# A change to a kernel

A Trainium2 kernel in raw Bass. Each change is traced through the code before it is run; then its result is given, and at the end why.

## The inputs

The reference program's inputs, by name, type and shape:

~~~text
L0_attn_x: float32 [16, 512, 128]
L0_attn_sf_w: float32 [128, 128]
L0_attn_sf_b: float32 [128]
L0_attn_mask: float32 [128, 128]
L0_attn_wq: float32 [128, 128]
L0_attn_bq: float32 [128]
L0_attn_wk: float32 [128, 128]
L0_attn_bk: float32 [128]
L0_attn_wv: float32 [128, 128]
L0_attn_bv: float32 [128]
L0_attn_wo: float32 [128, 128]
L0_attn_bo: float32 [128]
L0_attn_ff1_w: float32 [512, 128]
L0_attn_ff1_b: float32 [512]
L0_attn_ff2_w: float32 [128, 512]
L0_attn_ff2_b: float32 [128]
L0_attn_g1: float32 [128]
L0_attn_b1: float32 [128]
L0_attn_g2: float32 [128]
L0_attn_b2: float32 [128]
L0_attn_g3: float32 [128]
L0_attn_b3: float32 [128]
L0_ffn_wg: float32 [32, 128]
L0_ffn_w1: float32 [32, 128, 128]
L0_ffn_w2: float32 [32, 128, 128]
L0_ffn_w3: float32 [32, 128, 128]
L0_ffn_sw1: float32 [128, 128]
L0_ffn_sw2: float32 [128, 128]
L0_ffn_sw3: float32 [128, 128]
~~~

## The kernel

This version passes the check below. Parts that the changes do not touch are left out, as marked.

~~~python
from contextlib import ExitStack
import concourse.bass as bass
from concourse import mybir
FP32 = mybir.dt.float32
BF16 = mybir.dt.bfloat16
I32 = mybir.dt.int32
U32 = mybir.dt.uint32
ALU = mybir.AluOpType
ACT = mybir.ActivationFunctionType
AX = mybir.AxisListType.X
P = 128
NB, SEQ, D = 16, 512, 128
TILES = SEQ // P
NH, DH = 16, 8
FFC = 4
NE, TOPK, GROUPS, TOPG = 32, 4, 8, 4
GE = NE // GROUPS
NTOK = NB * SEQ
CAP = int(1.25 * NTOK * TOPK / NE)
CT = CAP // P
W_AT, ID_AT, SUM_AT = D, D + NE, D + NE + 1
ROW = D + NE + 2
SLOTS = 20
PARTS_Q = (0, 1, 2, 0, 1, 0)
PARTS_K = (0, 0, 0, 1, 1, 2)
NS = len(PARTS_Q)
SIDES, NH2, DEPTH_S = 2, NH // 2, 8
DIAGONAL, WIDE, REST = (0, 2), (1, 3), 4
LN_EPS, SUM_EPS = 1e-5, 1e-9
PE_AT = {"t1": -17, "sf": -15, "t2": -10, "q": -9, "k": -7, "v": 1, "pv": (5, 6, 7, 7), "by_token": 9, "ct": 28, "wo": 29, "t3": 35, "ff1": (36, 37, 38, 39), "ff2": (41, 42, 43, 44), "t4": 52, "logits": 54, "counts": 66}
# ... lines 31 to 36 stand in the diff
    def __init__(self, r, k, copies=2):
        self.r, self.k, self.copies = r, k, copies
        self.n = copies * r + k
        self.par = k % copies
        self.half = r + k // copies
    def shift(self, by):
        return Batch(self.r, self.k + by, self.copies)
    def live(self):
        return not isinstance(self.n, int) or 0 <= self.n < NB
def after(engine, semaphore, value):
# ... lines 47 to 55 stand in the diff
def run_sequences(iteration):
    for b in range(-2, NB + 4):
        iteration(Batch(0, b))
def build(nc, x, sfT, maskT, wqT, wkT, wvT, woT, ff1T, ff2T, sf_b, bq, bk, bv, bo, ff1_b, ff2_b,
          g1, b1, g2, b2, g3, b3, wgT, w1, w2, w3, sw1, sw2, sw3, out):
    x_v = x.rearrange("b (t p) d -> b p t d", p=P)
    out_v = out.rearrange("b (p t) d -> b p t d", p=P)
    slots = nc.dram_tensor("slots", [NE * NTOK, ROW], FP32, kind="Internal").ap()
    slots_v = slots.rearrange("(e n p) r -> e p n r", e=NE, p=P)[:, :, 0:CT, :]
    x2 = nc.dram_tensor("x2", [NTOK, D], FP32, kind="Internal").ap()
    x2_v = x2.rearrange("(b t p) d -> b p t d", p=P, t=TILES)
    y4 = nc.dram_tensor("y4", [NTOK * (TOPK + NE - 1) + CAP, D], FP32, kind="Internal").ap()
    y4_half = y4[0:NTOK * TOPK, :].rearrange("(h p c) d -> h p c d", p=P, c=TILES * TOPK // 2)
    y4_planes = y4[0:NTOK * TOPK, :].rearrange("(k b p t) d -> k p b t d", k=TOPK, b=NB, p=P)
    x2_rows = x2.rearrange("(b p t) d -> b p t d", p=P, t=TILES)
    xT = nc.dram_tensor("xT", [NB, D, SEQ], FP32, kind="Internal").ap()
    with ExitStack() as ctx:
        place = ctx
        def sb(name, shape, dt=FP32):
            return place.enter_context(nc.sbuf_tensor(name, shape, dt))
        def pair(name, shape, dt=FP32):
            return [sb(f"{name}_{i}", shape, dt) for i in range(2)]
        def sem(name):
            return ctx.enter_context(nc.semaphore(name))
# ... lines 80 to 82 left out
        WG = sb("WG", [P, NE])
# ... lines 84 to 92 left out
        IOTA_I = sb("IOTA_I", [P, NE], I32)
        IOTA_E = sb("IOTA_E", [P, NE])
# ... lines 95 to 97 left out
        ROWS = pair("ROWS", [P, TILES, ROW])
        X2T = sb("X2T", [P, SEQ])
        LG, ML = sb("LG", [P, TILES, NE]), sb("ML", [P, TILES, NE])
# ... lines 101 to 104 left out
        MR = sb("MR", [P, TILES, NE])
        SEL = sb("SEL", [P, TILES + 1, NE], BF16)
        EXWM, ZW = sb("EXWM", [P, 2, TILES, NE]), sb("ZW", [P, 2, TILES])
        EX, WM = EXWM[:, 0, :, :], EXWM[:, 1, :, :]
        PB = sb("PB", [P, TILES, NE])
        CARRY = sb("CARRY", [P, NE])
        D8 = sb("D8", [P, TILES, 8])
        IDX = pair("IDX", [P, TILES, TOPK], I32)
        seq_scope = ExitStack()
        place = seq_scope
# ... lines 115 to 138 left out
        LA = ctx.enter_context(nc.psum_tensor("LA", [P, 512], FP32))
# ... lines 140 to 144 left out
        rows_sent = [sem("rows_sent0"), sem("rows_sent1")]
        last_sent = [sem(f"last_sent{i}") for i in range(TOPK)]
# ... lines 147 to 150 left out
        setup_pool, setup_dve, setup_act = sem("setup_pool"), sem("setup_dve"), sem("setup_act")
        stacks_zeroed, sfw_ready, qk_weights = sem("stacks_zeroed"), sem("sfw_ready"), sem("qk_weights")
        dve_slots = sem("dve_slots")
# ... lines 154 to 176 left out
        (x2_ready, t4_done, x2T_ready, logits_done, lg_ready, nrmax_ready, ex_ready, sel_ready, counts_done,
         pos_ready, row_ready, id_ready, idx_ready) = (sem(n) for n in (
            "x2_ready", "t4_done", "x2T_ready", "logits_done", "lg_ready", "nrmax_ready", "ex_ready", "sel_ready",
            "counts_done", "pos_ready", "row_ready", "id_ready", "idx_ready"))
# ... lines 181 to 193 left out
        SETUP_POOL, SETUP_DVE = 16, 7
        BANDS = ((0, TILES), (TILES, 2 * TILES), (2 * TILES, CT))
        STACKED = 16 * 2 * NS
        SENT = 16 * TILES * TOPK
        seq_scope.close()
        place = ctx
# ... lines 200 to 204 left out
        TAKEN, RANK, IDS = ring("TAKEN", [P, CT, NE], FP32, 2), ring("RANK", [P, CT], FP32, 2), ring("IDS", [P, CT], I32)
# ... lines 206 to 231 left out
        for e in range(NE):
            CHUNKS += [(e, 0, 4), (e, 4, 4), (e, 8, 2), (SHARED, 2 * (e % 2), 2)]
        PER = len(CHUNKS) // NE
# ... lines 235 to 238 left out
        H3_BANK, OUT_BANK = [LA[:, :], LB[:, :]], [LC[:, :], O[:, :]]
# ... lines 240 to 242 left out
        def _(sp):
# ... lines 244 to 250 left out
            def iteration(b):
                c, e, nxt = b.shift(1), b.shift(-2), b.shift(2)
                if nxt.live() and not (isinstance(nxt.n, int) and nxt.n == 0):
                    after(sp, x_used, nxt.n - 1)
                    sp.dma_start(X[nxt.par][:, :, :], x_v[bass.ds(nxt.n, 1)].rearrange("o p t d -> (o p) t d")
                                 ).then_inc(x_in[nxt.par], 16)
                if c.live():
                    after(sp, sc_ready, SLOTS * (c.n - 1))
                    if c.n < 2:
                        sp.wait_ge(stacks_zeroed, 2 * (c.n + 1))
                    for part in range(3):
                        for stack, parts, order, ready in (
# ... lines 263 to 265 left out
                            for at in range(NS):
                                if order[at] == part:
                                    sp.dma_start(
                                        stack[c.par][at:P:DEPTH_S, :, :],
                                        parts[part][:, :].rearrange_multi_partition(
                                            "(g h) t -> g h t", g=SIDES * DH).to_physical()
                                    ).then_inc(stack_in[c.par], 16)
                if e.live():
                    sp.wait_ge(x2_ready, e.n + 1)
                    sp.dma_start(x2_v[bass.ds(e.n, 1)].rearrange("o p t d -> (o p) t d"),
                                 ROWS[e.par][:, :, 0:D]).then_inc(x2_stored[e.par], 16)
# ... lines 277 to 288 left out
            sp.wait_ge(rows_sent[0], SENT * (NB // 2))
            sp.wait_ge(rows_sent[1], SENT * (NB // 2 - 1))
            for e in range(NE):
                q = e % DEEP
                after(sp, out_saved, (e - DEEP) * PER + 3)
                if e < TOPK:
                    sp.wait_ge(last_sent[TOPK - 1 - e], 16 * TILES)
# ... lines 296 to 306 left out
            for rank, tile, landed in ((3, YA, ya_in), (2, YB, yb_in), (1, YA, ya_in)):
                experts_written(NE - 1 - rank)
# ... lines 309 to 313 left out
            experts_written(NE - 1)
# ... lines 315 to 323 left out
        def _(pool):
            nc.gpsimd.memset(IDENT[:, :], 0.0).then_inc(setup_pool, 1)
            nc.gpsimd.memset(CAUSAL[:, :], 1.0).then_inc(setup_pool, 1)
            nc.gpsimd.memset(EARLIER[:, :], 1.0).then_inc(setup_pool, 1)
            nc.gpsimd.memset(NEGHALF[:, :], -0.5).then_inc(setup_pool, 1)
            nc.gpsimd.memset(EPS[:, :], LN_EPS).then_inc(setup_pool, 1)
            nc.gpsimd.memset(ZERO[:, :], 0.0).then_inc(setup_pool, 1)
            nc.gpsimd.memset(STEP[:, :], float(SEQ)).then_inc(setup_pool, 1)
            nc.gpsimd.iota(IOTA_I[:, :], pattern=[[1, NE]], base=0, channel_multiplier=0).then_inc(setup_pool, 1)
            nc.gpsimd.iota(TOK_I[:, :], pattern=[[P, CT]], base=0, channel_multiplier=1).then_inc(setup_pool, 1)
            pool.wait_ge(setup_pool, 9)
            nc.gpsimd.affine_select(out=IDENT[:, :], in_=IDENT[:, :], compare_op=ALU.not_equal, fill=1.0, base=0,
                                    pattern=[[-1, P]], channel_multiplier=1).then_inc(setup_pool, 1)
            causal2 = CAUSAL[:, :].rearrange("p (a q) -> p a q", a=2)
            nc.gpsimd.affine_select(out=causal2, in_=causal2, compare_op=ALU.is_ge, fill=0.0, base=0,
                                    pattern=[[0, 2], [1, P]], channel_multiplier=-1).then_inc(setup_pool, 1)
            nc.gpsimd.affine_select(out=EARLIER[:, :], in_=EARLIER[:, :], compare_op=ALU.is_ge, fill=0.0, base=0,
                                    pattern=[[1, P]], channel_multiplier=-1).then_inc(setup_pool, 1)
            nc.gpsimd.tensor_copy(IOTA_E[:, :], IOTA_I[:, :]).then_inc(setup_pool, 1)
            nc.gpsimd.tensor_copy(TOK[:, :], TOK_I[:, :]).then_inc(setup_pool, 1)
            pool.wait_ge(setup_pool, 14)
            nc.gpsimd.affine_select(out=EARLIER[:, :], in_=EARLIER[:, :], compare_op=ALU.not_equal, fill=TAKEN_MARK, base=0,
                                    pattern=[[-1, P]], channel_multiplier=1).then_inc(setup_pool, 1)
            nc.gpsimd.tensor_scalar(CARRY[:, :], IOTA_E[:, :], float(NTOK), None, ALU.mult).then_inc(setup_pool, 1)
            def rstd(i, b):
                pool.wait_ge(aggr_done[i], b.n + 1)
                nc.gpsimd.tensor_tensor(VE[i][:, :], MV[i][:, :, 1], EPS[:, :], ALU.add).then_inc(eps_added[i], 1)
# ... lines 351 to 353 left out
            def row_bc(vec):
                return vec[:, :].unsqueeze(1).to_broadcast([P, TILES, D])
            def scatter(f, at):
                k, tile = TOPK - 1 - at // TILES, at % TILES
                sent = last_sent[k] if f.n == NB - 1 else rows_sent[f.par]
                if at == 0:
                    pool.wait_ge(idx_ready, f.n + 1)
                    pool.wait_ge(row_ready, f.n + 1)
                    pool.wait_ge(id_ready, f.n + 1)
                    nc.gpsimd.tensor_tensor(TOK[:, 0:TILES], TOK[:, 0:TILES], STEP[:, :], ALU.add
                                            ).then_inc(tok_next, 1)
                    if f.n < len(BANDS):
                        pool.wait_ge(filled[f.n], 16 * NE)
                pool.indirect_dma_start(
                    out=slots[:, :], out_offset=bass.IndirectOffsetOnAxis(ap=IDX[f.par][:, tile, k:k + 1], axis=0),
                    in_=ROWS[f.par][:, tile, :], in_offset=None,
                ).then_inc(sent, 16)
            def iteration(b):
                for s in range(SLOTS):
                    if c := due(b, s, POOL_AT["rstd0"]):
                        rstd(0, c)
                    if c := due(b, s, POOL_AT["xsf"]):
                        if c.n == 0:
                            pool.wait_ge(first_in, FIRST_IN)
                        pool.wait_ge(x_in[c.par], 16 * (c.half + 1))
                        after(pool, x_used, c.n)
                        nc.gpsimd.tensor_tensor(X1[:, :, :], X[c.par][:, :, :], row_bc(SFB), ALU.add
                                                ).then_inc(xsf_ready, 1)
                    if c := due(b, s, POOL_AT["rstd1"]):
                        rstd(1, c)
                    if c := due(b, s, POOL_AT["x1b"]):
# ... lines 385 to 388 left out
                        nc.gpsimd.tensor_tensor(X1B[c.par][:, :, :], X1[:, :, :], row_bc(BO), ALU.add)
                    if c := due(b, s, POOL_AT["xfb"]):
                        after(pool, xs_ready, c.n - 1)
                        nc.gpsimd.tensor_tensor(XFB[c.par][:, :, :], X[c.par][:, :, :], row_bc(FF2B), ALU.add
                                                ).then_inc(x_used, 1)
                    if c := due(b, s, POOL_AT["q_less2"]):
                        pool.wait_ge(q2_ready, c.n + 1)
                        nc.gpsimd.tensor_tensor(QP[2][:, :], QF[:, :], QP[1][:, :], ALU.subtract
                                                ).then_inc(q3_ready, 1)
                    if c := due(b, s, POOL_AT["k_less2"]):
                        pool.wait_ge(k2_ready, c.n + 1)
                        nc.gpsimd.tensor_tensor(KP[2][:, :], KF[:, :], KP[1][:, :], ALU.subtract
                                                ).then_inc(k3_ready, 1)
                    if d := due(b, s, POOL_AT["rstd2"]):
                        rstd(2, d)
                    if d := due(b, s, POOL_AT["xs"]):
                        pool.wait_ge(xm_ready, d.n + 1)
                        after(pool, x2_ready, d.n)
                        nc.gpsimd.tensor_tensor(XS[:, :, :], XM[:, :, :], XFB[d.par][:, :, :], ALU.add
# ... lines 408 to 414 stand in the diff
                            pool.wait_ge(rows_sent[p.par], SENT * (p.half + 1))
# ... lines 416 to 422 stand in the diff
            for k, (e, tile0, n) in enumerate(CHUNKS):
                if e == SHARED:
                    continue
                q = e % DEEP
                if tile0 == 0:
                    pool.wait_ge(ids_ready, e + 1)
                pool.wait_ge(out_saved, k + 1)
                for tile in range(tile0, tile0 + n):
                    pool.indirect_dma_start(
                        out=y4[:, :], out_offset=bass.IndirectOffsetOnAxis(ap=IDS[q][:, tile:tile + 1], axis=0),
                        in_=OUTB[q][:, tile, :], in_offset=None,
                    ).then_inc(scattered[q], 16)
            def rstd(a):
                q = a % SUMS
                pool.wait_ge(faggr_done, a + 1)
                nc.gpsimd.tensor_tensor(FVE[q][:, :], FMV[q][:, :, 1], EPS[:, :], ALU.add).then_inc(feps_added, 1)
# ... lines 439 to 441 left out
            for b in range(BY_DVE.stop, NB):
                pool.wait_ge(ya_in[b // 4], 32)
                pool.wait_ge(zx_added, NB + b + 1)
                nc.gpsimd.tensor_tensor(ZX[:, b, :, :], ZX[:, b, :, :], YA[:, b, :, :], ALU.add).then_inc(far_added, 1)
# ... lines 446 to 448 left out
        def _(dve):
            ticks = [0]
            nc.vector.memset(QS[0][:, :, :], 0.0).then_inc(stacks_zeroed, 1)
            nc.vector.memset(KS[0][:, :, :], 0.0).then_inc(stacks_zeroed, 1)
            def set_up(n, s):
                if (n, s) == (-2, 18):
                    dve.wait_ge(first_in, FIRST_IN)
                    nc.vector.tensor_tensor(SFW[:, :], SFT[:, :], MASKT[:, :], ALU.mult).then_inc(sfw_ready, 1)
                if (n, s) == (-1, 1):
                    dve.wait_ge(qkv_in, QKV_IN)
                    for i, weight in enumerate((WQ, WK)):
                        nc.vector.tensor_scalar(weight[:, :].rearrange("p (i d h) -> p i d h", i=SIDES, d=DH),
                                                H1[:, i, 0:D].rearrange("p (d h i) -> p i d h", d=DH, i=SIDES),
                                                (DH ** -0.5, 1.0)[i], None, ALU.mult).then_inc(qk_weights, 1)
# ... lines 463 to 465 left out
                if (n, s) == (-1, 13):
# ... lines 467 to 470 left out
                    nc.vector.memset(SEL[:, :, :], 0.0).then_inc(setup_dve, 1)
                    nc.vector.memset(FILL[:, :, :], 0.0).then_inc(stacks_zeroed, 1)
                if (n, s) == (-1, 18):
                    dve.wait_ge(stacks_zeroed, 5)
                    dve.wait_ge(setup_pool, SETUP_POOL)
                    nc.vector.memset(FILL[:, :, SUM_AT], 1.0).then_inc(setup_dve, 1)
                    nc.vector.tensor_scalar(FILL[:, :, ID_AT], TOK[:, :], float(TOPK * NTOK), None, ALU.add
# ... lines 478 to 486 left out
            def normalise(i, dst, src, b):
                dve.wait_ge(rstd_ready[i], b.n + 1)
                for t in range(TILES):
                    last = nc.vector.tensor_scalar(dst[:, t, 0:D], src[:, t, :], MV[i][:, t, 0:1],
                                                   RSTD[i][:, t:t + 1], ALU.subtract, ALU.mult)
# ... lines 492 to 494 left out
            def mask_group(b, s):
# ... lines 496 to 499 left out
                dve.wait_ge(sc_ready, SLOTS * b.n + s + 1)
                if j == 0:
                    after(dve, pv_done, 4 * b.n + hg - 1)
                for side in range(SIDES):
                    last = nc.vector.scalar_tensor_tensor(
                        out=att_diagonal(hg, side, h),
                        in0=SC[:, 2 * (s % 2) + side, :].rearrange("p (k q) -> p k q", k=TILES),
                        scalar=0.0, in1=CAUSAL[:, 0:P].unsqueeze(1).to_broadcast([P, TILES, P]),
                        op0=ALU.max, op1=ALU.mult)
                last.then_inc(relu_dve, 1)
            def context(b, hg, step):
                lc = LC[:, :].rearrange("p (t h r) -> p t h r", t=TILES, h=4)
                if step == 0:
                    dve.wait_ge(ot_done, 4 * b.n + hg + 1)
                    return nc.vector.tensor_scalar(DEN[:, :, :], lc[:, :, :, DH], SUM_EPS, None, ALU.add)
                if step == 1:
                    return nc.vector.reciprocal(RDEN[:, :, :], DEN[:, :, :])
                dst = CTX[:, :, 4 * DH * hg:4 * DH * (hg + 1)].rearrange("p t (h c) -> p t h c", h=4)
                if hg == 0:
                    after(dve, ct_done, b.n)
                nc.vector.tensor_tensor(dst, lc[:, :, :, 0:DH],
# ... lines 521 to 526 stand in the diff
                        mask_group(b, s)
                    after(dve, dve_slots, ticks[0])
                    last, owed = None, False
                    for step, name in ((1, "rden"), (2, "ctx")):
# ... lines 531 to 545 stand in the diff
                        last = stats(0, X[c.par])
                    if c := due(b, s, DVE_AT["norm0"]):
                        after(dve, t2_done, c.n)
                        normalise(0, NORM[0], X[c.par], c).then_inc(n1_ready, 1)
                        owed, last = owed or last is not None, None
                    if c := due(b, s, DVE_AT["x1"]):
                        dve.wait_ge(sf_done, c.n + 1)
                        dve.wait_ge(xsf_ready, c.n + 1)
                        nc.vector.tensor_tensor(X1[:, :, :], tiles(LA), X1[:, :, :], ALU.add
                                                       ).then_inc(x1_ready, 1)
                        owed, last = owed or last is not None, None
                    if c := due(b, s, DVE_AT["stats1"]):
                        dve.wait_ge(x1_ready, c.n + 1)
                        last = stats(1, X1)
                    if c := due(b, s, DVE_AT["norm1"]):
                        dve.wait_ge(t1_done, c.n + 1)
                        normalise(1, NORM[1], X1, c).then_inc(n2_ready, 1)
                        owed, last = owed or last is not None, None
                    if d := due(b, s, DVE_AT["norm2"]):
                        after(dve, t3_done, d.n)
                        normalise(2, NORM[2], XM, d).then_inc(n3_ready, 1)
                        owed, last = owed or last is not None, None
                    if c := due(b, s, DVE_AT["q_rest"]):
                        dve.wait_ge(q01_ready, c.n + 1)
                        after(dve, q3_ready, c.n)
                        nc.vector.scalar_tensor_tensor(out=QF[:, :], in0=LA[:, :], scalar=BQS[:, :], in1=QP[0][:, :],
                                                       op0=ALU.add, op1=ALU.subtract).then_inc(qr_ready, 1)
                        owed, last = owed or last is not None, None
                    if c := due(b, s, DVE_AT["k_rest"]):
                        dve.wait_ge(k01_ready, c.n + 1)
                        after(dve, k3_ready, c.n)
                        nc.vector.scalar_tensor_tensor(out=KF[:, :], in0=LA[:, :], scalar=BK[:, :], in1=KP[0][:, :],
                                                       op0=ALU.add, op1=ALU.subtract).then_inc(kr_ready, 1)
                        owed, last = owed or last is not None, None
                    if c := due(b, s, DVE_AT["v_out"]):
# ... lines 581 to 584 left out
                        nc.vector.tensor_tensor(
                            VONE[c.par][:, :, :, 0:DH], LA[:, :].rearrange("p (t h c) -> p t h c", t=TILES, h=NH),
                            BV[:, :].rearrange("p (h c) -> p h c", h=NH).unsqueeze(1).to_broadcast(
                                [P, TILES, NH, DH]), ALU.add).then_inc(v_ready, 1)
                        owed, last = owed or last is not None, None
                    if d := due(b, s, DVE_AT["xm"]):
# ... lines 591 to 593 left out
                        nc.vector.tensor_tensor(XM[:, :, :], tiles(LB), X1B[d.par][:, :, :], ALU.add
                                                       ).then_inc(xm_ready, 1)
                        owed, last = owed or last is not None, None
                    if d := due(b, s, DVE_AT["stats2"]):
                        dve.wait_ge(xm_ready, d.n + 1)
                        last = stats(2, XM)
                    if d := due(b, s, DVE_AT["xf"]):
                        dve.wait_ge(ff2_done, d.n + 1)
                        dve.wait_ge(xs_ready, d.n + 1)
                        nc.vector.tensor_tensor(XS[:, :, :], tiles(LB), XS[:, :, :], ALU.add
                                                       ).then_inc(xf_ready, 1)
                        owed, last = owed or last is not None, None
                    if e := due(b, s, DVE_AT["stats3"]):
                        dve.wait_ge(xf_ready, e.n + 1)
                        last = stats(3, XS)
                    if e := due(b, s, DVE_AT["norm3"]):
                        after(dve, rows_sent[e.par], SENT * e.half)
                        after(dve, x2_stored[e.par], 16 * e.half)
                        normalise(3, ROWS[e.par], XS, e).then_inc(x2_ready, 1)
                        owed, last = owed or last is not None, None
                    if e := due(b, s, DVE_AT["lg"]):
                        dve.wait_ge(logits_done, e.n + 1)
                        after(dve, ex_ready, e.n)
                        nc.vector.tensor_copy(LG[:, :, :], LB[:, 0:TILES * NE].rearrange(
                            "p (t e) -> p t e", t=TILES)).then_inc(lg_ready, 1)
                        owed, last = owed or last is not None, None
                    if e := due(b, s, DVE_AT["group_max"]):
                        dve.wait_ge(lg_ready, e.n + 1)
                        nc.vector.tensor_reduce(GM[:, :, :], LG[:, :, :].rearrange(
                            "p t (g m) -> p (t g) m", g=GROUPS), AX, ALU.max)
                        last = nc.vector.tensor_reduce(RMAX[:, :], LG[:, :, :], AX, ALU.max)
                    if e := due(b, s, DVE_AT["group_top"]):
                        for t in range(TILES):
                            last_max = nc.vector.max(GM8[:, t, :], GM[:, t, :])
                        last_max.then_inc(dve_slots, 1)
                        ticks[0] += 1
                        after(dve, ex_ready, e.n)
                        nc.vector.tensor_scalar(NRMAX[:, :], RMAX[:, :], -1.0, None, ALU.mult).then_inc(nrmax_ready, 1)
                        owed, last = True, None
                    if e := due(b, s, DVE_AT["group_four"]):
                        after(dve, dve_slots, ticks[0])
                        last = nc.vector.memset(GM8[:, :, TOPG:8], OUT_OF_REACH)
                    if e := due(b, s, DVE_AT["group_mark"]):
                        for t in range(TILES):
                            last = nc.vector.match_replace(GR[:, t, :], GM8[:, t, :], GM[:, t, :], OUT_OF_REACH)
                    if e := due(b, s, DVE_AT["group_left"]):
                        last = nc.vector.tensor_scalar(KG[:, :, :], GR[:, :, :], OUT_OF_REACH, -1e30, ALU.is_lt, ALU.mult)
                    if e := due(b, s, DVE_AT["masked"]):
                        last = nc.vector.tensor_tensor(
                            ML[:, :, :].rearrange("p t (g m) -> p (t g) m", g=GROUPS),
                            KG[:, :, :].rearrange("p t g -> p (t g)").unsqueeze(2).to_broadcast([P, TILES * GROUPS, GE]),
                            LG[:, :, :].rearrange("p t (g m) -> p (t g) m", g=GROUPS), ALU.add)
                    if e := due(b, s, DVE_AT["top"]):
                        for t in range(TILES):
                            last = nc.vector.max(M8[:, t, :], ML[:, t, :])
                    if e := due(b, s, DVE_AT["top_four"]):
                        last = nc.vector.memset(M8[:, :, TOPK:8], OUT_OF_REACH)
# ... lines 651 to 685 stand in the diff
                            owed, last = owed or last is not None, None
                    if last is None and owed:
                        last = nc.vector.memset(TICK[:, :], 0.0)
                    if last is not None:
                        last.then_inc(dve_slots, 1)
                        ticks[0] += 1
                    set_up(b.n, s)
            run_sequences(iteration)
            def destinations(e):
                q, r, later = e % DEEP, e % 2, NE - 1 - e
                dve.wait_ge(list_in[q], LISTED * (e // DEEP + 1))
                after(dve, scattered[q], SCATTERED * (e // DEEP))
                nc.vector.reciprocal(RSUM[r][:, :], LIST[q][:, :, SUM_AT]).then_inc(rsum_ready, 1)
                dve.wait_ge(rsum_ready, e + 1)
                nc.vector.scalar_tensor_tensor(out=WT[q][:, :], in0=LIST[q][:, :, W_AT + e], scalar=-1.0,
                                               in1=RSUM[r][:, :], op0=ALU.mult, op1=ALU.mult).then_inc(wt_ready, 1)
# ... lines 702 to 704 left out
                nc.vector.tensor_scalar(TAKEN[r][:, :, 0:later], LIST[q][:, :, W_AT + e + 1:W_AT + NE], 0.0, None,
                                        ALU.is_le).then_inc(taken_ready, 1)
                dve.wait_ge(taken_ready, e + 1)
                nc.vector.tensor_reduce(RANK[r][:, :], TAKEN[r][:, :, 0:later], AX, ALU.add).then_inc(rank_ready, 1)
                dve.wait_ge(rank_ready, e + 1)
                nc.vector.scalar_tensor_tensor(out=IDS[q][:, :], in0=RANK[r][:, :], scalar=float(NTOK),
                                               in1=LIST[q][:, :, ID_AT], op0=ALU.mult, op1=ALU.add
                                               ).then_inc(ids_ready, 1)
            def save(k):
# ... lines 714 to 716 left out
                if e == SHARED:
                    p = k // (2 * PER)
                    dve.wait_ge(shared_in[p % 2], 32 * (p // 2 + 1))
                    nc.vector.tensor_tensor(ZX[:, p, tile0:tile0 + n, :], src, X2B[p % 2][:, tile0:tile0 + n, :],
                                            ALU.add).then_inc(out_saved, 1)
                else:
                    dve.wait_ge(wt_ready, e + 1)
                    nc.vector.tensor_tensor(
                        OUTB[e % DEEP][:, tile0:tile0 + n, :], src,
                        WT[e % DEEP][:, tile0:tile0 + n].unsqueeze(2).to_broadcast([P, n, D]), ALU.mult
                    ).then_inc(out_saved, 1)
            for k, (e, tile0, n) in enumerate(CHUNKS):
# ... lines 729 to 732 left out
                nc.vector.tensor_tensor(HT[k % 2][:, 0:n * P], SH[k % 2][:, 0:n * P], H3_BANK[k % 2][:, 0:n * P],
                                        ALU.mult).then_inc(ht_ready, 1)
# ... lines 735 to 738 left out
            for j in range(2 * NB):
# ... lines 740 to 742 left out
                nc.vector.tensor_tensor(ZX[:, b, :, :], SUM_BANK[j % SUMS].rearrange("p (t d) -> p t d", t=TILES),
                                        ZX[:, b, :, :], ALU.add).then_inc(zx_added, 1)
            for b in BY_DVE:
                dve.wait_ge(ya_in[b // 4], 32)
                dve.wait_ge(zx_added, NB + b + 1)
                nc.vector.tensor_tensor(ZX[:, b, :, :], ZX[:, b, :, :], YA[:, b, :, :], ALU.add).then_inc(near_added, 1)
            for b in range(NB + 2):
                a = b - 2
                if a >= 0:
                    q = a % SUMS
                    dve.wait_ge(frstd_ready, a + 1)
                    nc.vector.scalar_tensor_tensor(out=FSHIFT[q][:, :], in0=FMV[q][:, :, 0], scalar=-1.0,
                                                   in1=FRSTD[q][:, :], op0=ALU.mult, op1=ALU.mult
# ... lines 756 to 770 left out
        def _(act):
            fills = {}
            for e in range(NE):
# ... lines 774 to 781 left out
            act.wait_ge(setup_pool, SETUP_POOL)
            nc.scalar.mul(WARM[:, :], ZERO[:, :], DH ** -0.5)
            act.wait_ge(first_in, FIRST_IN)
            def relu_group(b, s):
# ... lines 786 to 788 left out
                act.wait_ge(sc_ready, SLOTS * b.n + s + 1)
# ... lines 790 to 803 left out
            def iteration(b):
                for s in range(SLOTS):
# ... lines 806 to 813 left out
                    if (b.n, s) in zeros:
                        act.dma_start(y4_half[zeros[b.n, s]], FILL[:, 0:TILES * TOPK // 2, 0:D]
                                      ).then_inc(y4_zeroed, 16)
                    if b.live():
                        relu_group(b, s)
                    if c := due(b, s, ACT_AT["n1T"]):
                        act.wait_ge(t1_done, c.n + 1)
                        after(act, v_done, c.n)
                        nc.scalar.activation(NORMT[0][:, :], LA[:, :], ACT.Identity, bias=B1[:, :],
                                             scale=G1[:, :]).then_inc(n1T_ready, 1)
                    if c := due(b, s, ACT_AT["n2T"]):
                        act.wait_ge(t2_done, c.n + 1)
                        act.wait_ge(sf_done, c.n + 1)
                        nc.scalar.activation(NORMT[1][:, :], LA[:, :], ACT.Identity, bias=B2[:, :],
                                             scale=G2[:, :]).then_inc(n2T_ready, 1)
                    if c := due(b, s, ACT_AT["q_out"]):
                        act.wait_ge(q_done, c.n + 1)
                        p = c.shift(-1)
                        if p.live():
                            act.wait_ge(stack_in[p.par], STACKED * (p.half + 1))
                        if c.n == 0:
                            act.wait_ge(setup_act, 1)
                        nc.scalar.activation(QP[0][:, :], LA[:, :], ACT.Identity, bias=BQS[:, :]).then_inc(q01_ready, 1)
                    if e := due(b, s, ACT_AT["x2T"]):
# ... lines 838 to 841 left out
                    if c := due(b, s, ACT_AT["k_out"]):
                        act.wait_ge(k_done, c.n + 1)
                        p = c.shift(-1)
                        if p.live():
                            act.wait_ge(stack_in[p.par], STACKED * (p.half + 1))
                        nc.scalar.activation(KP[0][:, :], LA[:, :], ACT.Identity, bias=BK[:, :]).then_inc(k01_ready, 1)
                    if c := due(b, s, ACT_AT["q_part2"]):
                        act.wait_ge(qr_ready, c.n + 1)
                        nc.scalar.copy(QP[1][:, :], QF[:, :]).then_inc(q2_ready, 1)
                    if c := due(b, s, ACT_AT["k_part2"]):
                        act.wait_ge(kr_ready, c.n + 1)
                        nc.scalar.copy(KP[1][:, :], KF[:, :]).then_inc(k2_ready, 1)
                    if d := due(b, s, ACT_AT["ctT"]):
                        act.wait_ge(ct_done, d.n + 1)
                        after(act, wo_done, d.n)
                        nc.scalar.copy(CTXT[:, :], LB[:, :]).then_inc(ctT_ready, 1)
                    if d := due(b, s, ACT_AT["n3T"]):
                        if d.n == 0:
                            act.wait_ge(rest_in, REST_IN)
                        act.wait_ge(t3_done, d.n + 1)
                        after(act, ff1_done, FFC * d.n)
                        nc.scalar.activation(NORMT[2][:, :], LB[:, :], ACT.Identity, bias=B3[:, :],
                                             scale=G3[:, :]).then_inc(n3T_ready, 1)
                    for i in range(FFC):
                        if d := due(b, s, ACT_AT["h1"][i]):
                            act.wait_ge(ff1_done, FFC * d.n + i + 1)
                            if i == 0:
# ... lines 869 to 875 stand in the diff
                            last = nc.scalar.activation(EX[:, t, :], LG[:, t, :], ACT.Exp, bias=NRMAX[:, t:t + 1])
                        last.then_inc(ex_ready, 1)
                    for hg in range(4):
                        if q := due(b, s, ACT_AT["save"] + 5 * hg):
                            save_context(q, hg)
            run_sequences(iteration)
            def evacuate(j):
                k = OWN[j]
                n = CHUNKS[k][2] * P
                act.wait_ge(tr_done, j + 1)
                if j >= 2:
# ... lines 887 to 905 left out
        def _(pe):
            pe.wait_ge(setup_pool, SETUP_POOL)
            LA_USERS = {"t1": (n1T_ready, 1, 1), "sf": (x1_ready, 1, 1),
                        "t2": (n2T_ready, 1, 1), "q": (qr_ready, 1, 1), "k": (kr_ready, 1, 1),
                        "v": (v_ready, 1, 1), "counts": (pos_ready, 1, 1)}
# ... lines 911 to 916 left out
            def start_of(user):
                if user.startswith("by_token"):
                    return PE_AT["by_token"] + 5 * int(user[-1])
                at = PE_AT[user.split("_")[0]]
                return at[int(user[-1]) if user.startswith("ff1") else 0] if isinstance(at, tuple) else at
            def bank_read(users, user, sequence):
                start = start_of(user)
                others = sorted((name for name in users if name != user),
                                key=lambda name: (start - start_of(name)) % SLOTS)
                for name in others[:1] if not isinstance(sequence.n, int) else others:
                    semaphore, counts, which = users[name]
                    count = done_before(sequence, start, start_of(name))
                    if not isinstance(count, int) or count > 0:
                        pe.wait_ge(semaphore, counts * (count - 1) + which)
# ... lines 931 to 939 left out
            def scores(b, s):
                hg, j = divmod(s, 5)
                if s == 0:
                    pe.wait_ge(stack_in[b.par], STACKED * (b.half + 1))
                if s >= 2 or b.n > 0:
                    before, old = divmod(SLOTS * b.n + s - 2, 5)
# ... lines 946 to 949 left out
                q, k = QS[b.par], KS[b.par]
                bank = 2 * (s % 2)
                def block(h, side, at, key, query, count):
                    rows = slice(P // SIDES * side, P // SIDES * (side + 1))
                    return nc.tensor.matmul(SC[:, bank + side, at:at + count * P],
# ... lines 955 to 970 left out
            def context(b, hg, key):
# ... lines 972 to 978 left out
                for i in range(4):
                    att = ATT[hg % 2][:, SIDES * (i % 2) + i // 2, key * SEQ:(key + 1) * SEQ - key * P]
                    last = nc.tensor.matmul(O[32 * i:32 * i + DH + 1, key * P:SEQ], VONE[b.par][:, key, 4 * hg + i, :],
# ... lines 982 to 988 left out
            def iteration(b):
                for s in range(SLOTS):
                    if b.live():
                        scores(b, s)
                    for key in (0, 1, 3, 2):
                        for hg in range(4):
                            if q := due(b, s, PE_AT["pv"][key] + 5 * hg):
                                context(q, hg, key)
                    for hg in range(4):
                        if q := due(b, s, PE_AT["by_token"] + 5 * hg):
                            context_by_token(q, hg)
                    if c := due(b, s, PE_AT["t1"]):
                        pe.wait_ge(n1_ready, c.n + 1)
                        bank_read(LA_USERS, "t1", c)
                        transposes(LA, lambda t: NORM[0][:, t, :]).then_inc(t1_done, 1)
                    if c := due(b, s, PE_AT["sf"]):
# ... lines 1005 to 1008 left out
                        by_token(LA, NORMT[0], SFW[:, :], D).then_inc(sf_done, 1)
                    if c := due(b, s, PE_AT["t2"]):
                        pe.wait_ge(n2_ready, c.n + 1)
                        bank_read(LA_USERS, "t2", c)
                        transposes(LA, lambda t: NORM[1][:, t, :]).then_inc(t2_done, 1)
                    if c := due(b, s, PE_AT["q"]):
# ... lines 1015 to 1019 left out
                        nc.tensor.matmul(LA[:, :], WQ[:, :], NORMT[1][:, :], start=True, stop=True
                                         ).then_inc(q_done, 1)
                    if c := due(b, s, PE_AT["k"]):
                        bank_read(LA_USERS, "k", c)
                        nc.tensor.matmul(LA[:, :], WK[:, :], NORMT[1][:, :], start=True, stop=True
                                         ).then_inc(k_done, 1)
                    if c := due(b, s, PE_AT["v"]):
                        bank_read(LA_USERS, "v", c)
                        by_token(LA, NORMT[1], WV[:, :], D).then_inc(v_done, 1)
                    if d := due(b, s, PE_AT["ct"]):
# ... lines 1030 to 1032 left out
                    if d := due(b, s, PE_AT["wo"]):
# ... lines 1034 to 1038 left out
                    if d := due(b, s, PE_AT["t3"]):
# ... lines 1040 to 1042 left out
                    for i in range(FFC):
                        if d := due(b, s, PE_AT["ff1"][i]):
# ... lines 1045 to 1047 left out
                            nc.tensor.matmul((LB, LA)[i % 2][:, :], FF1[:, i * P:(i + 1) * P], NORMT[2][:, :],
                                             start=True, stop=True).then_inc(ff1_done, 1)
                    for t in range(TILES):
                        if d := due(b, s, PE_AT["ff2"][t]):
                            if t == 0:
                                pe.wait_ge(h1_ready, FFC * (d.n + 1))
                                bank_read(LB_USERS, "ff2", d)
                            for i in range(FFC):
                                last = nc.tensor.matmul(LB[:, t * P:(t + 1) * P], H1[:, i, t * P:(t + 1) * P],
                                                        FF2[:, i, :], start=i == 0, stop=i == FFC - 1)
                            if t == TILES - 1:
                                last.then_inc(ff2_done, 1)
                    if e := due(b, s, PE_AT["t4"]):
                        pe.wait_ge(x2_ready, e.n + 1)
                        bank_read(LC_USERS, "t4", e)
                        transposes(LC, lambda t: ROWS[e.par][:, t, 0:D]).then_inc(t4_done, 1)
                    if e := due(b, s, PE_AT["logits"]):
# ... lines 1065 to 1071 stand in the diff
                                         SEL[:, :, :].rearrange("p t e -> p (t e)"), start=True, stop=False)
                        for t in range(1, TILES + 1):
                            for before in range(t):
                                last = nc.tensor.matmul(LA[:, t * NE:(t + 1) * NE], ALLONE[:, :],
                                                        SEL[:, before, :], start=False,
                                                        stop=t == TILES and before == t - 1)
                        last.then_inc(counts_done, 1)
            run_sequences(iteration)
            def transpose(j):
                e, tile0, n = CHUNKS[OWN[j]]
                if tile0 == 0:
                    pe.wait_ge(list_in[e % DEEP], LISTED * (e // DEEP + 1))
# ... lines 1084 to 1111 left out
            pe.wait_ge(pos_ready, NB)
# ... lines 1113 to 1153 left out
def kernel(**inputs):
# ... lines 1155 to 1158 left out
    a = {n.split("_", 2)[2]: v for n, v in inputs.items() if n.startswith("L0_attn_")}
    m = {n.split("_", 2)[2]: v for n, v in inputs.items() if n.startswith("L0_ffn_")}
# ... lines 1161 to 1182 left out
~~~

## The check

Each version is built for the chip and then run in the instruction-level simulator with its race detector on. The run must end, and the outputs must be finite and agree with the reference within bounds. A version can fail by a data race, a semaphore race, a deadlock, NaN or inf, wrong values, a read of memory that it has not written, or a refusal by the build. The simulator fills memory that was never written with NaN and refuses most reads of bytes that still belong to an earlier tile.

## Change 1, to the kernel above

~~~diff
--- before.py
+++ after.py
@@ -31,6 +31,11 @@
 ACT_AT = {"n1T": -17, "n2T": -10, "q_out": -9, "k_out": -7, "q_part2": -6, "k_part2": -6, "save": 7, "ctT": 28, "n3T": 35, "h1": (36, 37, 38, 39), "x2T": 52, "exp": 60}
 DVE_AT = {"stats0": -22, "aggr0": -21, "norm0": -18, "x1": -15, "stats1": -14, "aggr1": -13, "norm1": -11, "q_rest": -9, "k_rest": -7, "v_out": 1, "den": 9, "rden": 10, "ctx": 11, "xm": 29, "stats2": 30, "aggr2": 31, "norm2": 33, "xf": 44, "stats3": 45, "aggr3": 46, "norm3": 49, "lg": 54, "group_max": 55, "group_top": 56, "group_four": 56, "group_mark": 57, "group_left": 58, "masked": 59, "top": 60, "top_four": 61, "top_mark": 62, "sel": 63, "weight_sum": 64, "row": 65, "pos": 66, "carry": 67, "slots8": 67, "idx": 68}
 POOL_AT = {"rstd0": -21, "xsf": -20, "rstd1": -12, "x1b": -10, "xfb": -8, "q_less2": -7, "k_less2": -5, "rstd2": 31, "xs": 31, "rstd3": 47, "row": 68, "scatter": (69, 70, 73, 74, 75, 75, 77, 77, 78, 78, 80, 81, 82, 83, 84, 85)}
+PE_LATE = {"counts": {NB - 3: 62, NB - 2: 58}}
+ACT_LATE = {"exp": {NB - 2: 57}}
+DVE_LATE = {"routing_end": {NB - 3: 63, NB - 2: 63}}
+POOL_LATE = {"row": {NB - 3: 62, NB - 2: 65},
+             "scatter": {NB - 3: (64,) * 6 + (68,) * 4 + (72,) * 6, NB - 2: (66,) * 5 + (68,) * 11}}
 TAKEN_MARK = float(2 ** 22)
 OUT_OF_REACH = 3e38
 class Batch:
@@ -47,9 +52,14 @@
     if isinstance(value, int) and value <= 0:
         return
     engine.wait_ge(semaphore, value)
-def due(b, slot, at):
+def due(b, slot, at, late={}):
     sequence = b.shift(-(at // SLOTS))
-    return sequence if at % SLOTS == slot and sequence.live() else None
+    if at % SLOTS == slot and sequence.live() and sequence.n not in late:
+        return sequence
+    for n, place in late.items():
+        if SLOTS * (b.n - n) + slot == place:
+            return b.shift(n - b.n)
+    return None
 def done_before(sequence, at, other):
     count = sequence.n - (other - at) // SLOTS
     return min(count, NB) if isinstance(count, int) else count
@@ -408,7 +418,7 @@
                                                 ).then_inc(xs_ready, 1)
                     if e := due(b, s, POOL_AT["rstd3"]):
                         rstd(3, e)
-                    if f := due(b, s, POOL_AT["row"]):
+                    if f := due(b, s, POOL_AT["row"], POOL_LATE["row"]):
                         after(pool, tok_next, f.n)
                         p = f.shift(-2)
                         if p.live():
@@ -416,7 +426,8 @@
                         nc.gpsimd.tensor_tensor(ROWS[f.par][:, :, ID_AT], TOK[:, 0:TILES], ZERO[:, :], ALU.add
                                                 ).then_inc(id_ready, 1)
                     for at in range(TILES * TOPK):
-                        if f := due(b, s, POOL_AT["scatter"][at]):
+                        late = {n: places[at] for n, places in POOL_LATE["scatter"].items()}
+                        if f := due(b, s, POOL_AT["scatter"][at], late):
                             scatter(f, at)
             run_sequences(iteration)
             pool.wait_ge(y4_zeroed, 16 * 2 * NB)
@@ -521,6 +532,55 @@
                                         RDEN[:, :, :].unsqueeze(3).to_broadcast([P, TILES, 4, DH]),
                                         ALU.mult).then_inc(ctx_ready, 1)
                 return None
+            def select(e):
+                after(dve, counts_done, e.n)
+                nc.vector.tensor_scalar(SEL[:, 0:TILES, :], MR[:, :, :], OUT_OF_REACH, None, ALU.is_ge
+                                        ).then_inc(sel_ready, 1)
+                dve.wait_ge(ex_ready, e.n + 1)
+                last = nc.vector.scalar_tensor_tensor(out=WM, in0=MR[:, :, :], scalar=OUT_OF_REACH, in1=EX,
+                                                      op0=ALU.is_ge, op1=ALU.mult)
+                return last
+            def sum_weights(e):
+                nc.vector.tensor_reduce(ZW[:, :, :], EXWM[:, :, :, :], AX, ALU.add)
+                last = nc.vector.scalar_tensor_tensor(
+                    out=ROWS[e.par][:, :, W_AT:W_AT + NE], in0=MR[:, :, :], scalar=OUT_OF_REACH, in1=WM,
+                    op0=ALU.is_lt, op1=ALU.subtract)
+                return last
+            def write_sum(e):
+                nc.vector.scalar_tensor_tensor(
+                    out=ROWS[e.par][:, :, SUM_AT], in0=ZW[:, 0, :], scalar=SUM_EPS, in1=ZW[:, 1, :],
+                    op0=ALU.mult, op1=ALU.add).then_inc(row_ready, 1)
+            def positions(f):
+                dve.wait_ge(counts_done, f.n + 1)
+                if f.n == 0:
+                    dve.wait_ge(setup_pool, SETUP_POOL)
+                last = nc.vector.tensor_tensor(
+                    PB[:, :, :], LA[:, 0:TILES * NE].rearrange("p (t e) -> p t e", t=TILES),
+                    CARRY[:, :].unsqueeze(1).to_broadcast([P, TILES, NE]), ALU.add)
+                return last
+            def carry_on(f):
+                nc.vector.tensor_tensor(CARRY[:, :], LA[:, TILES * NE:(TILES + 1) * NE], CARRY[:, :], ALU.add
+                                        ).then_inc(pos_ready, 1)
+            def first_slots(f):
+                for t in range(TILES):
+                    last = nc.vector.max(D8[:, t, :], PB[:, t, :])
+                return last
+            def indices(f):
+                after(dve, rows_sent[f.par], SENT * f.half)
+                nc.vector.tensor_scalar(IDX[f.par][:, :, :], D8[:, :, 0:TOPK], TAKEN_MARK, None,
+                                               ALU.subtract).then_inc(idx_ready, 1)
+            def settle(last):
+                last.then_inc(dve_slots, 1)
+                ticks[0] += 1
+                dve.wait_ge(dve_slots, ticks[0])
+            def routing_end(e):
+                settle(select(e))
+                settle(sum_weights(e))
+                write_sum(e)
+                settle(positions(e))
+                carry_on(e)
+                settle(first_slots(e))
+                indices(e)
             def iteration(b):
                 for s in range(SLOTS):
                     if b.live():
@@ -531,15 +591,10 @@
                         for hg in range(4):
                             if q := due(b, s, DVE_AT[name] + 5 * hg):
                                 owed, last = owed or last is not None, context(q, hg, step)
-                    if e := due(b, s, DVE_AT["weight_sum"]):
-                        nc.vector.tensor_reduce(ZW[:, :, :], EXWM[:, :, :, :], AX, ALU.add)
-                        last = nc.vector.scalar_tensor_tensor(
-                            out=ROWS[e.par][:, :, W_AT:W_AT + NE], in0=MR[:, :, :], scalar=OUT_OF_REACH, in1=WM,
-                            op0=ALU.is_lt, op1=ALU.subtract)
-                    if e := due(b, s, DVE_AT["row"]):
-                        nc.vector.scalar_tensor_tensor(
-                            out=ROWS[e.par][:, :, SUM_AT], in0=ZW[:, 0, :], scalar=SUM_EPS, in1=ZW[:, 1, :],
-                            op0=ALU.mult, op1=ALU.add).then_inc(row_ready, 1)
+                    if e := due(b, s, DVE_AT["weight_sum"], dict.fromkeys(DVE_LATE["routing_end"], -1)):
+                        last = sum_weights(e)
+                    if e := due(b, s, DVE_AT["row"], dict.fromkeys(DVE_LATE["routing_end"], -1)):
+                        write_sum(e)
                         owed, last = owed or last is not None, None
                     if c := due(b, s, DVE_AT["stats0"]):
                         dve.wait_ge(x_in[c.par], 16 * (c.half + 1))
@@ -651,35 +706,25 @@
                     if e := due(b, s, DVE_AT["top_mark"]):
                         for t in range(TILES):
                             last = nc.vector.match_replace(MR[:, t, :], M8[:, t, :], ML[:, t, :], OUT_OF_REACH)
-                    if e := due(b, s, DVE_AT["sel"]):
-                        after(dve, counts_done, e.n)
-                        nc.vector.tensor_scalar(SEL[:, 0:TILES, :], MR[:, :, :], OUT_OF_REACH, None, ALU.is_ge
-                                                ).then_inc(sel_ready, 1)
-                        dve.wait_ge(ex_ready, e.n + 1)
-                        last = nc.vector.scalar_tensor_tensor(out=WM, in0=MR[:, :, :], scalar=OUT_OF_REACH, in1=EX,
-                                                              op0=ALU.is_ge, op1=ALU.mult)
-                    if f := due(b, s, DVE_AT["pos"]):
-                        dve.wait_ge(counts_done, f.n + 1)
-                        if f.n == 0:
-                            dve.wait_ge(setup_pool, SETUP_POOL)
-                        last = nc.vector.tensor_tensor(
-                            PB[:, :, :], LA[:, 0:TILES * NE].rearrange("p (t e) -> p t e", t=TILES),
-                            CARRY[:, :].unsqueeze(1).to_broadcast([P, TILES, NE]), ALU.add)
-                    if f := due(b, s, DVE_AT["carry"]):
-                        nc.vector.tensor_tensor(CARRY[:, :], LA[:, TILES * NE:(TILES + 1) * NE], CARRY[:, :], ALU.add
-                                                ).then_inc(pos_ready, 1)
-                        owed, last = owed or last is not None, None
-                    if f := due(b, s, DVE_AT["slots8"]):
-                        for t in range(TILES):
-                            last = nc.vector.max(D8[:, t, :], PB[:, t, :])
-                    if f := due(b, s, DVE_AT["idx"]):
-                        after(dve, rows_sent[f.par], SENT * f.half)
-                        nc.vector.tensor_scalar(IDX[f.par][:, :, :], D8[:, :, 0:TOPK], TAKEN_MARK, None,
-                                                       ALU.subtract).then_inc(idx_ready, 1)
+                    if e := due(b, s, DVE_AT["sel"], dict.fromkeys(DVE_LATE["routing_end"], -1)):
+                        last = select(e)
+                    if f := due(b, s, DVE_AT["pos"], dict.fromkeys(DVE_LATE["routing_end"], -1)):
+                        last = positions(f)
+                    if f := due(b, s, DVE_AT["carry"], dict.fromkeys(DVE_LATE["routing_end"], -1)):
+                        carry_on(f)
+                        owed, last = owed or last is not None, None
+                    if f := due(b, s, DVE_AT["slots8"], dict.fromkeys(DVE_LATE["routing_end"], -1)):
+                        last = first_slots(f)
+                    if f := due(b, s, DVE_AT["idx"], dict.fromkeys(DVE_LATE["routing_end"], -1)):
+                        indices(f)
                         owed, last = owed or last is not None, None
                     for hg in range(4):
                         if q := due(b, s, DVE_AT["den"] + 5 * hg):
                             owed, last = owed or last is not None, context(q, hg, 0)
+                    for n, place in DVE_LATE["routing_end"].items():
+                        if SLOTS * (b.n - n) + s == place:
+                            routing_end(b.shift(n - b.n))
+                            owed, last = owed or last is not None, None
                     for i in range(4):
                         if q := due(b, s, DVE_AT[f"aggr{i}"]):
                             aggregate(i)
@@ -869,7 +914,7 @@
                                 after(act, ff2_done, d.n)
                             nc.scalar.activation(H1[:, i, :], (LB, LA)[i % 2][:, :], ACT.Relu, bias=FF1B[:, i:i + 1]
                                                  ).then_inc(h1_ready, 1)
-                    if e := due(b, s, ACT_AT["exp"]):
+                    if e := due(b, s, ACT_AT["exp"], ACT_LATE["exp"]):
                         act.wait_ge(nrmax_ready, e.n + 1)
                         after(act, row_ready, e.n)
                         for t in range(TILES):
@@ -1065,7 +1110,7 @@
                         pe.wait_ge(x2T_ready, e.n + 1)
                         bank_read(LB_USERS, "logits", e)
                         by_token(LB, X2T, WG[:, :], NE).then_inc(logits_done, 1)
-                    if e := due(b, s, PE_AT["counts"]):
+                    if e := due(b, s, PE_AT["counts"], PE_LATE["counts"]):
                         pe.wait_ge(sel_ready, e.n + 1)
                         bank_read(LA_USERS, "counts", e)
                         nc.tensor.matmul(LA[:, 0:(TILES + 1) * NE], EARLIER[:, :],
~~~

### Trace

1. Hunks in diff order.
   - Tables: `PE_LATE`, `ACT_LATE`, `DVE_LATE`, `POOL_LATE` give new places for sequences NB-3 = 13 and NB-2 = 14.
   - `due` gains `late`: a listed sequence leaves its ordinary place and comes due where `SLOTS * (b.n - n) + slot == place`.
   - Pool: `row` and `scatter` use the tables; buffers ROWS, IDX, TOK; semaphores id_ready, rows_sent.
   - DVE helpers `select` to `indices`, plus `settle` and `routing_end`: SEL, EXWM, ZW, ROWS, PB, CARRY, D8, IDX, bank LA; semaphores sel_ready, row_ready, pos_ready, idx_ready, dve_slots.
   - DVE slot loop: seven blocks now call the helpers through `dict.fromkeys(DVE_LATE["routing_end"], -1)`, and `routing_end` is called where place is 63.
   - ACT: `exp` of sequence 14 moves to 57. PE: `counts` of 13 moves to 62, of 14 to 58.

2. `due` without a table. With `late={}`, `sequence.n not in late` is always true and the loop is empty, so callers without a table behave as before. The default dictionary is never mutated. Nothing changes there.

3. `due` with place 62 and n = 13: `20 * (b.n - 13) + slot == 62` gives b.n = 16, slot 2. The range of `run_sequences` is -2 to 19, so the trip exists. The returned `b.shift(n - b.n)` is Batch 13 with par 1 and half 6. The positive places work as meant.

4. `due` with place -1. Is -1 a place that never occurs? `20 * (b.n - n) + slot == -1` has the solution b.n = n - 1, slot = 19, because 20 * (-1) + 19 = -1. For n = 13 that is b.n = 12, s = 19; for n = 14, b.n = 13, s = 19. Both trips are in the range. So all seven blocks fire for sequence 13 at b = 12, slot 19, and `due` returns a Batch object, which is truthy. In global slots this is 12 * 20 + 19 = 259, whereas sequence 13's selection belongs near 13 * 20 + 63 = 323.

5. What DVE executes in slot 259, in code order. First `after(dve, dve_slots, ticks[0])`, which covers earlier ticks. No `rden` or `ctx` is due at slot 19 (10 + 5hg and 11 + 5hg are 0 or 1 modulo 5, and 19 is 4). Then `weight_sum` gives `last = sum_weights(13)`:
   `nc.vector.tensor_reduce(ZW[:, :, :], EXWM[:, :, :, :], AX, ALU.add)` and a write of `ROWS[1][:, :, W_AT:W_AT + NE]`.
   Directly after it comes `row`, that is `write_sum(13)`, which reads `ZW[:, 0, :]` and `ZW[:, 1, :]`.

6. Is the ZW read ordered after the ZW write? In the ordinary schedule `weight_sum` is at 64 and `row` at 65; the slot boundary puts an increment of dve_slots after the first and `after(dve, dve_slots, ticks[0])` before the second. In `routing_end` the call `settle(sum_weights(e))` does the same. In slot 259 neither stands between them: `sum_weights` carries no increment, and `write_sum` waits on nothing. The Trainium skill states that the Vector engine's drain does not make a same-engine read after a write safe, and that the compiler treats it as needing a semaphore. One instruction lies between the two, which was measured to hide stale data on silicon, but no semaphore orders the pair. This is a data race on ZW, present on every schedule.

7. The same two helpers against other engines. ROWS[1] at that time: sequence 9 also has par 1, and its scatters sit at 180 + 69 to 180 + 85 = slots 249 to 265. Ten of them (69 to 78) are issued by Pool slot 258. Each reads `ROWS[f.par][:, tile, :]`, all 162 columns, the weight columns included. The only DVE wait for those transfers is `after(dve, rows_sent[e.par], SENT * e.half)` at `norm3` of sequence 11, slot 220 + 49 = 269, which is later than 259. So DVE overwrites weight and sum columns while indirect DMAs that nothing orders may still be reading them. A second race.

8. EXWM. ACT's `exp` of sequence 10 is at slot 260. It waits for `nrmax_ready` 11 (DVE slot 256) and `row_ready` 10 (row of sequence 9, slot 245). Both are met without slot 259, so the ACT write of EX and DVE's `tensor_reduce` of EXWM have no order either. A third race. `write_sum(13)` also increments `row_ready` to 11 early, so it would release scatter of sequence 10 on the wrong increment.

9. Further in slot 259 stands `select(13)`: `after(dve, counts_done, e.n)` waits for counts_done >= 13. Counts made by then are sequences with 20n + 66 < 259, n up to 9, so 10. Counts 10 on PE is at slot 266 and needs `sel_ready` 11, which DVE would give at 263. DVE cannot get there, so the run stops for ever. The deadlock is also certain, but follows the accesses of steps 5 to 8 in DVE's own program.

10. PE place 58 of sequence 14: slot 280 + 58 = 338. `ff1` i = 3 of sequence 15 writes LA at 300 + 39 = 339. `bank_read(LA_USERS, "counts", e)` still computes from start 66. If `ff1_3` is a user of LA (the lines that fill the rest of the table are left out), count = 14 + 2 = 16 and the wait is h1_ready >= 4 * 15 + 4 = 64, for a matmul that PE issues one slot later. That would be a second deadlock. If it is not a user, ff1_3 would be guarded only for counts 13. This lies after slot 259.

11. PE place 62 of sequence 13: slot 322; LA users ff1_1 and ff1_3 of sequence 14 are at 317 and 319, and the next ones at 337. The computed counts, 15 for both, refer to work already issued. This place holds.

12. ACT `exp` of 14 at slot 337 needs nrmax_ready from DVE slot 336 and row_ready 14 from `routing_end(13)` at 323. No cycle is visible there.

13. Operands of the moved helpers are unchanged text: SBUF and LA sources on the Vector engine, one PSUM input each. No allocation is added, so no refusal by the build is visible.

14. Weighing. The place -1 is reachable at slot 19 of the previous trip. There DVE first runs `sum_weights(13)` and `write_sum(13)` back to back with no semaphore over ZW, and writes ROWS[1] and reads EXWM unordered with the scatters and with ACT. Only afterwards, in the same slot, does it stop at counts_done >= 13. The race comes first and does not depend on the schedule; the deadlock is the next candidate. The forecast is a data race.

Verdict before the run: it fails with a data race (chance of passing: 2 in 100).

### Result

The version failed with a data race.

~~~text
RaceCondition: Single-core race (core 0)
WRITE(ROWS_1) without proper synchronization with prior op READ(ROWS_1) that updates rows_sent1 to 1168, but this WRITE only waited on rows_sent1 >= 1024. The prior op is SDMA packets on SWDGE queue 0 (qPoolDynamic) engines 0,1,2,3,4,5,6,7,8,9,10,11,12,13,14,15 (#152 on engine 0).
Prior Instruction I-1723 :  PL DMACopy out=[dt.float32@slots_set:[[162, 262144], [1, 162]]] in=[dt.float32@ROWS_1_set:[[648, 128], [1, 162]], dt.int32@IDX_1_set+1:[[16, 128], [1, 1]], R[Pool_last_index_1721]] queue=qPoolDynamic mode=Copy oob_is_err=True cce_op=AluOpType.bypass single_packet=False ant_dge_precooked=False  update:S[rows_sent1]+=16
Current Instruction I-5729 : DVE TensorScalarPtr out=[dt.float32@ROWS_1_set+128:[[648, 128], [162, 4], [1, 32]]] in=[dt.float32@MR_set:[[128, 128], [1, 128]], 300000000000000000000000000000000000000, dt.float32@EXWM_set+128:[[256, 128], [1, 128]]] op0=AluOpType.is_lt reverse0=False op1=AluOpType.subtract reverse1=False apply_transpose=False is_tensor_scalar_addr=False is_scalar_tensor_tensor=True is_tensor_tensor_scan=False negate_second_output=False 
~~~

## Trying a fix

Steps 4 and 7: place -1 matches slot 19 of trip 12. The write is `sum_weights(13)`; its last wait, 1024 = 4 * 256, came from `norm3` of 9, and 1168 is sequence 9's ninth scatter. Negative places must never match. Step 10's likely deadlock is mended too: place 59 follows `ff1_3`.

~~~diff
--- before.py
+++ after.py
@@ -32,5 +32,5 @@
 DVE_AT = {"stats0": -22, "aggr0": -21, "norm0": -18, "x1": -15, "stats1": -14, "aggr1": -13, "norm1": -11, "q_rest": -9, "k_rest": -7, "v_out": 1, "den": 9, "rden": 10, "ctx": 11, "xm": 29, "stats2": 30, "aggr2": 31, "norm2": 33, "xf": 44, "stats3": 45, "aggr3": 46, "norm3": 49, "lg": 54, "group_max": 55, "group_top": 56, "group_four": 56, "group_mark": 57, "group_left": 58, "masked": 59, "top": 60, "top_four": 61, "top_mark": 62, "sel": 63, "weight_sum": 64, "row": 65, "pos": 66, "carry": 67, "slots8": 67, "idx": 68}
 POOL_AT = {"rstd0": -21, "xsf": -20, "rstd1": -12, "x1b": -10, "xfb": -8, "q_less2": -7, "k_less2": -5, "rstd2": 31, "xs": 31, "rstd3": 47, "row": 68, "scatter": (69, 70, 73, 74, 75, 75, 77, 77, 78, 78, 80, 81, 82, 83, 84, 85)}
-PE_LATE = {"counts": {NB - 3: 62, NB - 2: 58}}
+PE_LATE = {"counts": {NB - 3: 62, NB - 2: 59}}
 ACT_LATE = {"exp": {NB - 2: 57}}
 DVE_LATE = {"routing_end": {NB - 3: 63, NB - 2: 63}}
@@ -58,5 +58,5 @@
         return sequence
     for n, place in late.items():
-        if SLOTS * (b.n - n) + slot == place:
+        if 0 <= place == SLOTS * (b.n - n) + slot:
             return b.shift(n - b.n)
     return None
~~~

The seven blocks now skip sequences 13 and 14, so only `routing_end` runs them, at DVE slots 323 and 343. Counts 14 stands at PE slot 339 after `ff1_3` of 15, so the likely wait for h1_ready 64 can be met and no later feed-forward matmul overwrites LA before `positions(14)` reads it. The left-out `LA_USERS` lines and waits around the moved scatters remain the risk; every printed wait traced has an earlier producer. Chance of passing: 84 in 100.

The patched version passed the check.

The run confirms that the version with both edits passes; it was not run on a chip. The bound `0 <= place` cures the early calls, and the late places stay. Place 59 rests on the left-out `LA_USERS` lines, was not tested alone, and gives up the place before `ff1_3`. "its last wait ... came from `norm3` of 9" is false: `indices(9)` waited for 1024 later. "every printed wait traced has an earlier producer" is false: `sel_ready` 15 comes from DVE slot 343.

## Why change 1 failed

The rule that decides is that an engine's write over a DMA's source must be ordered after that DMA's completion, which here its full count on `rows_sent[1]` shows. The Trainium skill's page on DMA says that only the full count shows a transfer done, so a chip could send overwritten rows. Before the change, `norm3` of the same sequence waited for the older scatters, and `sum_weights` stood after it in DVE's program.

The trace in hindsight. The forecast was right. Step 4 decided it and step 7 named the reported pair.

- Step 7, "The only DVE wait for those transfers", is false: `indices` of sequence 11, slot 288, also waits for `rows_sent[1]` >= 1280.
- Step 8, "would release scatter of sequence 10", is false: that scatter also waits for `idx_ready` >= 11.
- Step 13, "one PSUM input each", is false: of the helpers, `positions` and `carry_on` alone read LA.
- Step 14 puts ZW ahead, but the `ROWS` write stands before `write_sum`'s ZW read.

The races on ZW and EXWM and the hang at `select(13)` go unreported; the patched version no longer makes the early calls behind them.

Step 10 rested on left-out LA users. Its deadlock is likely, not run; the patched version issues that matmul in slot 339, after `ff1_3` of the same slot.

To carry over. When a schedule table uses a number for "not here", put it into the matching equation over the whole trip range, since a negative place can fall in the preceding trip. For each block that then fires early, list the waits that its usual predecessors supplied.
